# A change to a kernel

A Trainium2 kernel in Tile for eight cores. Each change is traced through the code before it is run; then its result is given, and at the end why.

## The inputs

From the reference program:

~~~python
kernel_name = 'mk_xattn_ffn_d1_seqx_r2_02179f'
~~~

The reference program's inputs, by name, type and shape, before any split over the cores:

~~~text
x: bfloat16 [32, 512, 512]
ctx_1024: bfloat16 [32, 512, 512]
L0_xattn_Wq: bfloat16 [512, 512]
L0_xattn_bq: bfloat16 [512]
L0_xattn_Wk: bfloat16 [512, 512]
L0_xattn_bk: bfloat16 [512]
L0_xattn_Wv: bfloat16 [512, 512]
L0_xattn_bv: bfloat16 [512]
L0_ffn_W: bfloat16 [512, 512]
L0_ffn_b: bfloat16 [512]
L0_ffn_lora_down: bfloat16 [4, 100]
L0_ffn_lora_up: bfloat16 [50, 4]
L0_ffn_down_aux: bfloat16 [100, 512]
L0_ffn_up_aux: bfloat16 [512, 50]
~~~

## The kernel

This version passes the check below.

~~~python
from concourse import mybir
from concourse.bass import MemoryType
from concourse.libnrt import PhysicalAddress, logical_to_physical_core_id
from concourse.masks import make_identity
from concourse.replica_groups import get_dma_mask_from_physical
P = 128
D = 512
T = 4
NB = 4
EPS = 1e-5
BF = mybir.dt.bfloat16
F32 = mybir.dt.float32
ALU = mybir.AluOpType
ACTF = mybir.ActivationFunctionType
AX = mybir.AxisListType.X
GROUP = [list(range(8))]
def input_shard_spec():
    sh = (("core_a", "core_b", "hbm"), None, None)
    return {"x": sh, "ctx_1024": sh}
def kernel(tc, ins, outs):
    nc = tc.nc
    x, ctx = ins["x"], ins["ctx_1024"]
    V, S, PE, G = nc.vector, nc.scalar, nc.tensor, nc.gpsimd
    outv = outs[0].rearrange("(r b) (t p) d -> b t p r d", b=NB, p=P)
    def tiled(ap):
        return ap.rearrange("(t p) d -> p t d", p=P)
    with (
        tc.sbuf_pool(name="const", bufs=1) as cst,
        tc.tile_pool(name="dr", bufs=1, space=MemoryType.DRAM) as dr,
        tc.sbuf_pool(name="work", bufs=2) as wk,
        tc.sbuf_pool(name="small", bufs=4) as sm,
        tc.psum_pool(name="mm", bufs=6) as pmm,
        tc.psum_pool(name="tp", bufs=2) as ptp,
    ):
        recv_d = dr.tile([2, 7, P, T * D], BF, name="recv_d")
        recv = cst.tile([P, 7, 2, T * D], BF, name="recv")
        xs = [cst.tile([P, T, D], BF, name=f"x{b}") for b in range(NB)]
        xb = [cst.tile([P, T, D], BF, name=f"xb{b}") for b in range(NB)]
        cs = [wk.tile([P, T, D], BF, name="cs") for b in range(NB)]
        wq = cst.tile([P, T, D], BF, name="wq")
        wkk = cst.tile([P, T, D], BF, name="wkk")
        wvT = cst.tile([P, T, D], BF, name="wvT")
        wvn = cst.tile([P, T, D], BF, name="wvn")
        wfn = cst.tile([P, T, D], BF, name="wfn")
        m_sb = cst.tile([P, T, D], BF, name="m_sb")
        wfT = cst.tile([P, T, D], BF, name="wfT")
        ident = cst.tile([P, P], BF, name="ident")
        bv_bc = cst.tile([P, D], BF, name="bv_bc")
        b_bc = cst.tile([P, D], BF, name="b_bc")
        bq_c = cst.tile([P, T], BF, name="bq_c")
        c_col = cst.tile([P, T], F32, name="c_col")
        ldT = cst.tile([100, 4], BF, name="ldT")
        lup = cst.tile([50, 4], BF, name="lup")
        dax = cst.tile([100, D], BF, name="dax")
        uax = cst.tile([P, T, 50], BF, name="uax")
        uaxT = cst.tile([50, D], BF, name="uaxT")
        t1 = cst.tile([4, D], BF, name="t1")
        t2 = cst.tile([4, D], BF, name="t2")
        eps_c = cst.tile([P, 1], F32, name="eps_c")
        junk = cst.tile([P, D], BF, name="junk")
        S.preload_act_table_set("natural_log_exp_and_others")
        wqv, wkv = tiled(ins["L0_xattn_Wq"]), tiled(ins["L0_xattn_Wk"])
        V.memset(junk[:], 0.0)
        for h in (0, 2):
            nc.sync.dma_start(wq[:, h:h + 2, :], wqv[:, h:h + 2, :])
            nc.sync.dma_start(wkk[:, h:h + 2, :], wkv[:, h:h + 2, :])
        nc.sync.dma_start(cs[0][:], tiled(ctx[0]))
        nc.sync.dma_start(wvn[:], tiled(ins["L0_xattn_Wv"]))
        nc.sync.dma_start(xs[0][:], tiled(x[0]))
        with nc.allow_non_contiguous_dma(reason="small"):
            nc.sync.dma_start(bq_c[:], ins["L0_xattn_bq"].rearrange("(t p) -> p t", p=P))
            nc.sync.dma_start(ldT[:], ins["L0_ffn_lora_down"].rearrange("r d -> d r"))
        nc.sync.dma_start(dax[:], ins["L0_ffn_down_aux"][:])
        nc.sync.dma_start(lup[:], ins["L0_ffn_lora_up"][:])
        nc.sync.dma_start(uax[:], tiled(ins["L0_ffn_up_aux"]))
        nc.sync.dma_start(wfn[:], tiled(ins["L0_ffn_W"]))
        nc.sync.dma_start(cs[1][:], tiled(ctx[1]))
        nc.sync.dma_start(xs[1][:], tiled(x[1]))
        nc.sync.dma_start(bv_bc[:], ins["L0_xattn_bv"][:].partition_broadcast(P))
        nc.sync.dma_start(b_bc[:], ins["L0_ffn_b"][:].partition_broadcast(P))
        for b in range(2, NB):
            nc.sync.dma_start(cs[b][:], tiled(ctx[b]))
            nc.sync.dma_start(xs[b][:], tiled(x[b]))
        V.memset(eps_c[:], EPS)
        make_identity(nc, ident[:])
        for b in range(NB):
            for t in range(T):
                G.tensor_add(xb[b][:, t, :], xs[b][:, t, :], bv_bc[:])
        def land(b, s):
            return recv_d[b, s] if b < 2 else recv[:, s, b - 2, :]
        def center_rows(dst, src):
            st = sm.tile([P, 6], F32, name="stw")
            mv = sm.tile([P, 2], F32, name="mvw")
            V.bn_stats(st[:], src)
            V.bn_aggr(mv[:], st[:])
            V.tensor_scalar(dst, src, mv[:, 0:1], None, ALU.subtract)
        def prep_m():
            pss = [pmm.tile([P, D], F32, name="mm") for _ in range(T)]
            for e in range(T):
                for dt in range(T):
                    PE.matmul(pss[dt][:], wq[:, e, dt * P:(dt + 1) * P], wkk[:, e, :], start=e == 0, stop=e == T - 1)
            for dt in range(T):
                if dt % 2:
                    V.tensor_copy(m_sb[:, dt, :], pss[dt][:])
                else:
                    S.copy(m_sb[:, dt, :], pss[dt][:])
            ps = pmm.tile([P, D], F32, name="mm")
            for dt in range(T):
                for e in range(T):
                    PE.matmul(ps[:, dt:dt + 1], wkk[:, e, dt * P:(dt + 1) * P], bq_c[:, e:e + 1], start=e == 0, stop=e == T - 1)
            V.tensor_copy(c_col[:], ps[:, 0:T])
        def warm():
            ps = pmm.tile([P, D], F32, name="mm")
            for _ in range(7):
                PE.matmul(ps[:], junk[:, 0:P], junk[:], start=True, stop=True)
        def u_f0():
            tp = ptp.tile([P, 2, T, P], BF, name="tp")
            for t in range(T):
                PE.transpose(tp[0:50, 0, t, :], uax[:, t, :], ident[:])
            S.copy(uaxT[:].rearrange("p (t n) -> p t n", t=T), tp[0:50, 0, :, :])
            ps = pmm.tile([P, D], F32, name="mm")
            PE.matmul(ps[0:4, :], ldT[:], dax[:], start=True, stop=True)
            S.copy(t1[:], ps[0:4, :])
        def u_f1():
            ps = pmm.tile([P, D], F32, name="mm")
            PE.matmul(ps[0:4, :], lup[:], uaxT[:], start=True, stop=True)
            S.copy(t2[:], ps[0:4, :])
        def u_fw(t):
            ps = pmm.tile([P, D], F32, name="mm")
            PE.matmul(ps[:], t2[:, t * P:(t + 1) * P], t1[:], start=True, stop=True)
            we = wk.tile([P, D], F32, name="we")
            V.tensor_add(we[:], ps[:], wfn[:, t, :])
            center_rows(wq[:, t, :], we[:])
        def transpose_pair(dst, src, t0, eng):
            tp = ptp.tile([P, 2, T, P], BF, name="tp")
            for j in range(2):
                for k in range(T):
                    PE.transpose(tp[:, j, k, :], src[:, t0 + j, k * P:(k + 1) * P], ident[:])
            o = dst[:, :, t0 * P:(t0 + 2) * P].rearrange("p k (j n) -> p j k n", j=2)
            if eng is V:
                V.tensor_copy(o, tp[:])
            else:
                S.copy(o, tp[:])
        def transpose_tile(dst, src, t):
            tp = ptp.tile([P, T, P], BF, name="tp")
            for k in range(T):
                PE.transpose(tp[:, k, :], src[:, t, k * P:(k + 1) * P], ident[:])
            S.copy(dst[:, :, t * P:(t + 1) * P], tp[:])
        def stats1(b):
            mv = sm.tile([P, T, 2], F32, name="mva")
            for t in range(T):
                st = sm.tile([P, 6], F32, name="sta")
                V.bn_stats(st[:], xs[b][:, t, :])
                V.bn_aggr(mv[:, t, :], st[:])
            rstd = sm.tile([P, T], F32, name="rstda")
            S.activation(rstd[:], mv[:, :, 1], ACTF.Ln, bias=eps_c[:])
            S.activation(rstd[:], rstd[:], ACTF.Exp, scale=-0.5)
            xn = wk.tile([P, T, D], BF, name="xn", bufs=1)
            for t in range(T):
                V.tensor_scalar(xn[:, t, :], xs[b][:, t, :], mv[:, t, 0:1], rstd[:, t:t + 1], ALU.subtract, ALU.mult)
            return xn
        st_b = [dict() for _ in range(NB)]
        def u_ln(b):
            st_b[b]["xn"] = stats1(b)
        def u_ct(b, t0):
            if t0 == 0:
                st_b[b]["cT"] = wk.tile([P, T, D], BF, name="cT")
            transpose_pair(st_b[b]["cT"], cs[b], t0, S if t0 else V)
        def u_xt(b, t0):
            if t0 == 0:
                st_b[b]["xT"] = wk.tile([P, T, D], BF, name="xT")
            transpose_pair(st_b[b]["xT"], st_b[b]["xn"], t0, S if t0 else V)
        def u_v(b, t):
            if t == 0:
                st_b[b]["v"] = wk.tile([P, T, D], BF, name="v")
            ps = mm4(st_b[b]["cT"], t, wvT)
            S.copy(st_b[b]["v"][:, t, :], ps[:])
        def u_q(b, e):
            if e == 0:
                st_b[b]["qT"] = wk.tile([P, T, D], BF, name="qT")
            ps = mm4(m_sb, e, st_b[b]["xT"])
            V.tensor_scalar(st_b[b]["qT"][:, e, :], ps[:], c_col[:, e:e + 1], None, ALU.add)
        def mm4(lhs, t, rhs):
            ps = pmm.tile([P, D], F32, name="mm")
            for k in range(T):
                PE.matmul(ps[:], lhs[:, k, t * P:(t + 1) * P], rhs[:, k, :], start=k == 0, stop=k == T - 1)
            return ps
        def u_s(b, t):
            d = st_b[b]
            if t == 0:
                for n in ("p", "pT", "x1", "x1T"):
                    d[n] = wk.tile([P, T, D], BF, name=n)
            ps = mm4(d["qT"], t, d["cT"])
            nm = sm.tile([P, 1], F32, name="nm")
            V.reduce_max(nm[:], ps[:], AX, negate=True)
            rs = sm.tile([P, 1], F32, name="rs")
            ri = d["ri", t] = sm.tile([P, 1], F32, name="ri")
            S.activation(d["p"][:, t, :], ps[:], ACTF.Exp, bias=nm[:], accum_out=rs[:])
            V.reciprocal(ri[:], rs[:])
        def u_pt(b, t):
            transpose_tile(st_b[b]["pT"], st_b[b]["p"], t)
        def u_av(b, t):
            d = st_b[b]
            ps = mm4(d["pT"], t, d["v"])
            x1 = d["x1"]
            sx = sm.tile([P, 1], F32, name="sx")
            V.scalar_tensor_tensor(x1[:, t, :], ps[:], d["ri", t][:], xb[b][:, t, :], ALU.mult, ALU.add, accum_out=sx[:])
            nmean = sm.tile([P, 1], F32, name="nmean")
            V.tensor_scalar(nmean[:], sx[:], -1.0 / D, None, ALU.mult)
            ss = sm.tile([P, 1], F32, name="ss")
            d["nmean", t], d["ss", t] = nmean, ss
        def u_x1t(b, t):
            d = st_b[b]
            transpose_tile(d["x1T"], d["x1"], t)
            ss = d["ss", t]
            S.activation(junk[:], d["x1"][:, t, :], ACTF.Square, bias=d["nmean", t][:], accum_out=ss[:])
            r2 = d["r2", t] = sm.tile([P, 1], F32, name="r2")
            S.activation(r2[:], ss[:], ACTF.Ln, bias=eps_c[:], scale=1.0 / D)
            S.activation(r2[:], r2[:], ACTF.Exp, scale=-0.5)
            x1b = d["x1b", t] = wk.tile([P, D], BF, name="x1b")
            V.tensor_add(x1b[:], d["x1"][:, t, :], b_bc[:])
        def u_ffn(b, t):
            d = st_b[b]
            ps = mm4(d["x1T"], t, wfT)
            V.scalar_tensor_tensor(xb[b][:, t, :], ps[:], d["r2", t][:], d["x1b", t][:], ALU.mult, ALU.add)
        def go(f, j):
            if 0 <= j < NB * T:
                f(j // T, j % T)
        def slot(i, fill_a, fill_b):
            go(u_pt, i)
            go(u_x1t, i - 1)
            go(u_s, i + 1)
            for f in fill_a:
                f()
            go(u_av, i)
            go(u_ffn, i - 1)
            for f in fill_b:
                f()
        def front(b):
            if b >= NB:
                return [([], [])] * T
            return [
                ([lambda: u_ln(b), lambda: u_ct(b, 0)], [lambda: u_ct(b, 2), lambda: u_v(b, 0)]),
                ([lambda: u_v(b, 1), lambda: u_xt(b, 0)], [lambda: u_v(b, 2), lambda: u_xt(b, 2)]),
                ([lambda: u_v(b, 3), lambda: u_q(b, 0)], [lambda: u_q(b, 1)]),
                ([lambda: u_q(b, 2)], [lambda: u_q(b, 3)]),
            ]
        warm()
        prep_m()
        u_ct(0, 0)
        u_ct(0, 2)
        transpose_pair(wvT, wvn, 0, V)
        transpose_pair(wvT, wvn, 2, S)
        u_ln(0)
        u_v(0, 0)
        u_v(0, 1)
        u_xt(0, 0)
        u_f0()
        u_v(0, 2)
        u_xt(0, 2)
        u_f1()
        u_v(0, 3)
        for t in range(T):
            u_q(0, t)
            u_fw(t)
        u_s(0, 0)
        fr = front(1)
        for f in fr[0][0] + fr[0][1]:
            f()
        transpose_pair(wfT, wq, 0, V)
        transpose_pair(wfT, wq, 2, S)
        for b in range(NB):
            nf = front(b + 2)
            for t in range(T):
                slot(b * T + t, *(fr[t + 1] if t < T - 1 else nf[0]))
            fr = nf
        slot(NB * T, [], [])
        pieces = [(b, t) for b in range(NB) for t in range(T)]
        with tc.collective(replica_groups=GROUP, shared_outs=[recv[:], recv_d[:]], sems=len(pieces)) as cc:
            for arm in tc.SwitchCoreId([mybir.EngineType.Pool, mybir.EngineType.SP], n=128):
                lg = arm.logical
                r = lg % 8
                root = logical_to_physical_core_id(lg - r, arm.node_id_4)
                if r:
                    dst = PhysicalAddress.from_phys(root, node_id=arm.node_id_4)
                    mask = get_dma_mask_from_physical(int(arm) % 128, root)
                    mask = sum(1 << i for i in [i for i in range(16) if mask >> i & 1][:8])
                    for i, (b, t) in enumerate(pieces):
                        cc.remote_dma(
                            land(b, r - 1)[:, t * D:(t + 1) * D], xb[b][:, t, :],
                            remote_sem=cc.sems[i], pid=dst.pnc, routing_id=dst.rid, dma_engine_mask=mask,
                        )
                else:
                    cc.wait_entry_barrier(synchronizes=[recv[:], recv_d[:]])
                    for i, (b, t) in enumerate(pieces):
                        nc.sync.dma_start(outv[b, t, :, 0, :], xb[b][:, t, :])
                        cols = slice(t * D, (t + 1) * D)
                        got = recv_d[b][:, :, cols] if b < 2 else recv[:, :, b - 2, cols]
                        cc.wait_inc(cc.sems[i], 7 * 8, acquire=[got])
                        src = got.rearrange("s p d -> p s d") if b < 2 else got
                        nc.sync.dma_start(outv[b, t, :, 1:8, :], src)
~~~

## The check

Each version is built for the chip and then run in the instruction-level simulator with its race detector on. The run must end, and the outputs must be finite and agree with the reference within bounds. A version can fail by a data race, a semaphore race, a deadlock, NaN or inf, wrong values, a read of memory that it has not written, or a refusal by the build. The simulator fills memory that was never written with NaN and refuses most reads of bytes that still belong to an earlier tile. Tile gives a tile its slot at its first write; tiles of one tag take their slots in the order in which the code first writes them, while other ready work may be reordered; a deadlock over slots is found when the kernel is built.

## Change 1, to the kernel above

~~~diff
--- before.py
+++ after.py
@@ -6,6 +6,8 @@
 P = 128
 D = 512
 T = 4
+R = 8
+C = D // R
 NB = 4
 EPS = 1e-5
 BF = mybir.dt.bfloat16
@@ -15,8 +17,14 @@
 AX = mybir.AxisListType.X
 GROUP = [list(range(8))]
 def input_shard_spec():
-    sh = (("core_a", "core_b", "hbm"), None, None)
-    return {"x": sh, "ctx_1024": sh}
+    every = ("core_a", "core_b", "hbm")
+    return {
+        "x": (every, None, None),
+        "ctx_1024": (every, None, None),
+        "L0_xattn_Wk": (None, every),
+        "L0_ffn_W": (every, None),
+        "L0_ffn_up_aux": (every, None),
+    }
 def kernel(tc, ins, outs):
     nc = tc.nc
     x, ctx = ins["x"], ins["ctx_1024"]
@@ -38,12 +46,15 @@
         xb = [cst.tile([P, T, D], BF, name=f"xb{b}") for b in range(NB)]
         cs = [wk.tile([P, T, D], BF, name="cs") for b in range(NB)]
         wq = cst.tile([P, T, D], BF, name="wq")
-        wkk = cst.tile([P, T, D], BF, name="wkk")
+        wks = cst.tile([P, T, C], BF, name="wks")
         wvT = cst.tile([P, T, D], BF, name="wvT")
         wvn = cst.tile([P, T, D], BF, name="wvn")
-        wfn = cst.tile([P, T, D], BF, name="wfn")
-        m_sb = cst.tile([P, T, D], BF, name="m_sb")
-        wfT = cst.tile([P, T, D], BF, name="wfT")
+        wfs = cst.tile([C, D], BF, name="wfs")
+        wcs = cst.tile([C, D], BF, name="wcs")
+        m_own = cst.tile([P, T * C + 2], BF, name="m_own")
+        m_all = cst.tile([P, R, T * C + 2], BF, name="m_all")
+        wf_own = cst.tile([P, T * C], BF, name="wf_own")
+        wf_all = cst.tile([P, R, T * C], BF, name="wf_all")
         ident = cst.tile([P, P], BF, name="ident")
         bv_bc = cst.tile([P, D], BF, name="bv_bc")
         b_bc = cst.tile([P, D], BF, name="b_bc")
@@ -52,28 +63,27 @@
         ldT = cst.tile([100, 4], BF, name="ldT")
         lup = cst.tile([50, 4], BF, name="lup")
         dax = cst.tile([100, D], BF, name="dax")
-        uax = cst.tile([P, T, 50], BF, name="uax")
-        uaxT = cst.tile([50, D], BF, name="uaxT")
+        uas = cst.tile([C, 50], BF, name="uas")
+        uasT = cst.tile([50, C], BF, name="uasT")
         t1 = cst.tile([4, D], BF, name="t1")
-        t2 = cst.tile([4, D], BF, name="t2")
+        t2 = cst.tile([4, C], BF, name="t2")
         eps_c = cst.tile([P, 1], F32, name="eps_c")
         junk = cst.tile([P, D], BF, name="junk")
         S.preload_act_table_set("natural_log_exp_and_others")
-        wqv, wkv = tiled(ins["L0_xattn_Wq"]), tiled(ins["L0_xattn_Wk"])
         V.memset(junk[:], 0.0)
-        for h in (0, 2):
-            nc.sync.dma_start(wq[:, h:h + 2, :], wqv[:, h:h + 2, :])
-            nc.sync.dma_start(wkk[:, h:h + 2, :], wkv[:, h:h + 2, :])
+        nc.sync.dma_start(wq[:], tiled(ins["L0_xattn_Wq"]))
+        with nc.allow_non_contiguous_dma(reason="small"):
+            nc.scalar.dma_start(wks[:], tiled(ins["L0_xattn_Wk"]))
+            nc.scalar.dma_start(bq_c[:], ins["L0_xattn_bq"].rearrange("(t p) -> p t", p=P))
         nc.sync.dma_start(cs[0][:], tiled(ctx[0]))
         nc.sync.dma_start(wvn[:], tiled(ins["L0_xattn_Wv"]))
         nc.sync.dma_start(xs[0][:], tiled(x[0]))
         with nc.allow_non_contiguous_dma(reason="small"):
-            nc.sync.dma_start(bq_c[:], ins["L0_xattn_bq"].rearrange("(t p) -> p t", p=P))
             nc.sync.dma_start(ldT[:], ins["L0_ffn_lora_down"].rearrange("r d -> d r"))
         nc.sync.dma_start(dax[:], ins["L0_ffn_down_aux"][:])
         nc.sync.dma_start(lup[:], ins["L0_ffn_lora_up"][:])
-        nc.sync.dma_start(uax[:], tiled(ins["L0_ffn_up_aux"]))
-        nc.sync.dma_start(wfn[:], tiled(ins["L0_ffn_W"]))
+        nc.sync.dma_start(uas[:], ins["L0_ffn_up_aux"][:])
+        nc.sync.dma_start(wfs[:], ins["L0_ffn_W"][:])
         nc.sync.dma_start(cs[1][:], tiled(ctx[1]))
         nc.sync.dma_start(xs[1][:], tiled(x[1]))
         nc.sync.dma_start(bv_bc[:], ins["L0_xattn_bv"][:].partition_broadcast(P))
@@ -83,54 +93,57 @@
             nc.sync.dma_start(xs[b][:], tiled(x[b]))
         V.memset(eps_c[:], EPS)
         make_identity(nc, ident[:])
-        for b in range(NB):
-            for t in range(T):
-                G.tensor_add(xb[b][:, t, :], xs[b][:, t, :], bv_bc[:])
         def land(b, s):
             return recv_d[b, s] if b < 2 else recv[:, s, b - 2, :]
-        def center_rows(dst, src):
-            st = sm.tile([P, 6], F32, name="stw")
-            mv = sm.tile([P, 2], F32, name="mvw")
-            V.bn_stats(st[:], src)
-            V.bn_aggr(mv[:], st[:])
-            V.tensor_scalar(dst, src, mv[:, 0:1], None, ALU.subtract)
         def prep_m():
-            pss = [pmm.tile([P, D], F32, name="mm") for _ in range(T)]
-            for e in range(T):
-                for dt in range(T):
-                    PE.matmul(pss[dt][:], wq[:, e, dt * P:(dt + 1) * P], wkk[:, e, :], start=e == 0, stop=e == T - 1)
-            for dt in range(T):
-                if dt % 2:
-                    V.tensor_copy(m_sb[:, dt, :], pss[dt][:])
-                else:
-                    S.copy(m_sb[:, dt, :], pss[dt][:])
             ps = pmm.tile([P, D], F32, name="mm")
             for dt in range(T):
                 for e in range(T):
-                    PE.matmul(ps[:, dt:dt + 1], wkk[:, e, dt * P:(dt + 1) * P], bq_c[:, e:e + 1], start=e == 0, stop=e == T - 1)
-            V.tensor_copy(c_col[:], ps[:, 0:T])
+                    PE.matmul(ps[:, dt * C:(dt + 1) * C], wq[:, e, dt * P:(dt + 1) * P], wks[:, e, :], start=e == 0, stop=e == T - 1)
+            for h in range(2):
+                for e in range(T):
+                    PE.matmul(ps[h * C:(h + 1) * C, T * C:T * C + 1], wks[:, e, :], bq_c[:, e:e + 1], start=e == 0, stop=e == T - 1)
+            S.copy(m_own[:, 0:T * C], ps[:, 0:T * C])
+            S.copy(m_own[:, T * C:].bitcast(F32), ps[:, T * C:T * C + 1])
         def warm():
             ps = pmm.tile([P, D], F32, name="mm")
             for _ in range(7):
                 PE.matmul(ps[:], junk[:, 0:P], junk[:], start=True, stop=True)
-        def u_f0():
+        def prep_f():
             tp = ptp.tile([P, 2, T, P], BF, name="tp")
-            for t in range(T):
-                PE.transpose(tp[0:50, 0, t, :], uax[:, t, :], ident[:])
-            S.copy(uaxT[:].rearrange("p (t n) -> p t n", t=T), tp[0:50, 0, :, :])
+            PE.transpose(tp[0:50, 0, 0, 0:C], uas[:], ident[0:C, 0:C])
+            S.copy(uasT[:], tp[0:50, 0, 0, 0:C])
             ps = pmm.tile([P, D], F32, name="mm")
             PE.matmul(ps[0:4, :], ldT[:], dax[:], start=True, stop=True)
-            S.copy(t1[:], ps[0:4, :])
-        def u_f1():
-            ps = pmm.tile([P, D], F32, name="mm")
-            PE.matmul(ps[0:4, :], lup[:], uaxT[:], start=True, stop=True)
-            S.copy(t2[:], ps[0:4, :])
-        def u_fw(t):
-            ps = pmm.tile([P, D], F32, name="mm")
-            PE.matmul(ps[:], t2[:, t * P:(t + 1) * P], t1[:], start=True, stop=True)
-            we = wk.tile([P, D], F32, name="we")
-            V.tensor_add(we[:], ps[:], wfn[:, t, :])
-            center_rows(wq[:, t, :], we[:])
+            V.tensor_copy(t1[:], ps[0:4, :])
+            ps = pmm.tile([P, D], F32, name="mm")
+            PE.matmul(ps[0:4, 0:C], lup[:], uasT[:], start=True, stop=True)
+            S.copy(t2[:], ps[0:4, 0:C])
+            ps = pmm.tile([P, D], F32, name="mm")
+            PE.matmul(ps[0:C, :], t2[:], t1[:], start=True, stop=True)
+            we = wk.tile([C, D], F32, name="we", bufs=1)
+            V.tensor_add(we[:], ps[0:C, :], wfs[:])
+            st = sm.tile([C, 6], F32, name="stw")
+            mv = sm.tile([C, 2], F32, name="mvw")
+            V.bn_stats(st[:], we[:])
+            V.bn_aggr(mv[:], st[:])
+            V.tensor_scalar(wcs[:], we[:], mv[:, 0:1], None, ALU.subtract)
+            tp = ptp.tile([P, 2, T, P], BF, name="tp")
+            for k in range(T):
+                PE.transpose(tp[:, 0, k, 0:C], wcs[:, k * P:(k + 1) * P], ident[0:C, 0:C])
+            S.copy(wf_own[:].rearrange("p (k c) -> p k c", k=T), tp[:, 0, :, 0:C])
+        def gather():
+            with tc.collective(replica_groups=GROUP, shared_outs=[m_all[:], wf_all[:]], sems=2) as cc:
+                for sem, every, own in zip(cc.sems, (m_all, wf_all), (m_own, wf_own)):
+                    cc.remote_dma_broadcast_einops(every[:], own[:], remote_sem=sem, repeat="R p f -> S p R f")
+                for sem, every in zip(cc.sems, (m_all, wf_all)):
+                    cc.wait_inc(sem, 16, acquire=[every[:]])
+            for h in range(2):
+                half = slice(h * C, (h + 1) * C)
+                V.tensor_copy(c_col[half, :], m_all[half, h::2, T * C:].bitcast(F32)[:, :, 0])
+            for b in range(NB):
+                for t in range(T):
+                    G.tensor_add(xb[b][:, t, :], xs[b][:, t, :], bv_bc[:])
         def transpose_pair(dst, src, t0, eng):
             tp = ptp.tile([P, 2, T, P], BF, name="tp")
             for j in range(2):
@@ -178,7 +191,9 @@
         def u_q(b, e):
             if e == 0:
                 st_b[b]["qT"] = wk.tile([P, T, D], BF, name="qT")
-            ps = mm4(m_sb, e, st_b[b]["xT"])
+            ps = pmm.tile([P, D], F32, name="mm")
+            for k in range(T):
+                PE.matmul(ps[:], m_all[:, 2 * e:2 * e + 2, k * C:(k + 1) * C], st_b[b]["xT"][:, k, :], start=k == 0, stop=k == T - 1)
             V.tensor_scalar(st_b[b]["qT"][:, e, :], ps[:], c_col[:, e:e + 1], None, ALU.add)
         def mm4(lhs, t, rhs):
             ps = pmm.tile([P, D], F32, name="mm")
@@ -221,7 +236,9 @@
             V.tensor_add(x1b[:], d["x1"][:, t, :], b_bc[:])
         def u_ffn(b, t):
             d = st_b[b]
-            ps = mm4(d["x1T"], t, wfT)
+            ps = pmm.tile([P, D], F32, name="mm")
+            for k in range(T):
+                PE.matmul(ps[:], d["x1T"][:, k, t * P:(t + 1) * P], wf_all[:, :, k * C:(k + 1) * C], start=k == 0, stop=k == T - 1)
             V.scalar_tensor_tensor(xb[b][:, t, :], ps[:], d["r2", t][:], d["x1b", t][:], ALU.mult, ALU.add)
         def go(f, j):
             if 0 <= j < NB * T:
@@ -254,21 +271,18 @@
         u_ln(0)
         u_v(0, 0)
         u_v(0, 1)
+        prep_f()
+        gather()
         u_xt(0, 0)
-        u_f0()
         u_v(0, 2)
         u_xt(0, 2)
-        u_f1()
         u_v(0, 3)
         for t in range(T):
             u_q(0, t)
-            u_fw(t)
         u_s(0, 0)
         fr = front(1)
         for f in fr[0][0] + fr[0][1]:
             f()
-        transpose_pair(wfT, wq, 0, V)
-        transpose_pair(wfT, wq, 2, S)
         for b in range(NB):
             nf = front(b + 2)
             for t in range(T):
~~~

### Trace

1. Hunks in order.
 - Constants `R = 8`, `C = 64`.
 - `input_shard_spec`: Wk sharded by columns ([512, 64] a core), ffn_W and up_aux by rows ([64, 512], [64, 50]).
 - Tiles: `wkk, wfn, m_sb, wfT, uax, uaxT` go; `wks, wfs, wcs, m_own, m_all, wf_own, wf_all, uas, uasT` come; `t2` shrinks.
 - Loads: `wq` in one DMA, `wks` and `bq_c` on the scalar queue, `uas` and `wfs` on sync.
 - The `G.tensor_add` loop for `xb` moves into `gather`; `center_rows` goes.
 - `prep_m`: one PSUM tile, columns 0..256, then two copies into `m_own`.
 - `prep_f` replaces `u_f0`, `u_f1`, `u_fw`; tags `tp`, `mm`, `we` (bufs=1), `stw`, `mvw`.
 - `gather`: a second collective with 2 semaphores, then `c_col` and `xb`.
 - `u_q` and `u_ffn` read `m_all` and `wf_all`.
 - Schedule: `prep_f(); gather()` after `u_v(0, 1)`; the `wfT` transposes go.

2. Shapes of the loads. `wks[:]` is [128, 4, 64] and `tiled(Wk)` of [512, 64] is [128, 4, 64]. `uas` [64, 50] and `wfs` [64, 512] match their shards. The runs of `wks` are 128 bytes, slow but contiguous. Closed.

3. `prep_m` product. For dt = 0, e = 0..3 the output is `ps[:, 0:64]`; for dt = 3 it is `ps[:, 192:256]`. Does a later `start` destroy an earlier group? Each group finishes its four matmuls before the next starts. The Trainium skill's PSUM page says that `first_mm` clears the bits over the bank and leaves the data readable. Sums 0..255 therefore survive.

4. The bias groups. `ps[h * C:(h + 1) * C, T * C:T * C + 1]` puts h = 0 on partitions 0-63 and h = 1 on 64-127, column 256. Stationary `wks[:, e, :]` has 64 columns, so M = 64 fits both. Start partition 64 is a permitted column tile, and K = 128 means a single row tile, so no two row tiles meet in the bank. The groups run one after the other on disjoint quadrants. Column 256 is full on all 128 partitions. Closed.

5. `m_own` copies. Columns 0..255 go to bf16. `m_own[:, T * C:].bitcast(F32)` is two bf16 at byte 512, one aligned fp32 word, fed from an fp32 PSUM column. Row length is 516 bytes, so rank slices in `m_all` begin at 516r, also a multiple of 4. All 258 elements are written before the send. Could the low half of the fp32 look like a bf16 NaN? Some bit patterns do. The broadcast moves `m_own` to `m_all` with equal dtypes, and no arithmetic reads columns 256-257 as bf16: `u_q` stops at 4 * 64 = 256. Whether a finiteness check looks at a DMA's payload is not shown; a small risk is kept.

6. `c_col`. For h = 1, `m_all[64:128, 1::2, 256:]` takes ranks 1, 3, 5, 7. At e = 2 this is rank 5, partition 64 + j, which holds c for column 5 * 64 + j = 320 + j. The needed index is e * 128 + p = 256 + 64 + j = 320 + j. For h = 0, e = 3: rank 6, 384 + j, as needed. Input and output both start at partition 64, or both at 0. The strided bitcast has rank step 2 * 516 bytes = 258 words and a word-aligned offset. `c_col` is fully written before `u_q(0, 0)`.

7. `u_q`. Stationary `m_all[:, 2 * e:2 * e + 2, k * C:(k + 1) * C]` is [128, 2, 64], 128 columns. Rank r slice k holds rows k * 128 + p of M and columns r * 64 + c. At e = 1, ranks 2 and 3 give columns 128..255; the old `m_sb[:, k, e * P:...]` gave the same. Is a two-run stationary operand legal? Partitions come from dim 0 and the later dims are element steps along the partition (258 and 1), which the operand encoding has room for. Closed by that.

8. `prep_f`. The transpose of `uas` [64, 50] with a 64 x 64 identity gives [50, 64], an even count from an aligned start. `lup` [50, 4] with `uasT` [50, 64] gives [4, 64]; `t2` [4, 64] with `t1` [4, 512] gives [64, 512]. `we` adds one PSUM and one SBUF input. Row statistics run along the free dim, so owning whole rows keeps the centering exact. Is any never-written PSUM read? The second `tp` writes `tp[:, 0, k, 0:C]` for k = 0..3 and the copy reads exactly `tp[:, 0, :, 0:C]`. Closed. Each slot release follows its copy; `we` with bufs=1 is allocated once.

9. `u_ffn`. `wf_all[p, r, k * 64 + c]` is Wf[r * 64 + c, k * 128 + p]. The moving operand [128, 8, 64] is 512 columns in row order, one bank. It equals the removed `wfT[:, k, :]`. For k = 3 columns are 192..255. Closed.

10. The semaphores. `wait_inc(sem, 16)` per buffer against 7 * 8 in the final collective, where a send over 8 engines gives 8. Is 16 right? If a broadcast splits 16 engines over 8 destinations, each destination receives 2 from each of 8 senders: 16. The helper's engine split is not printed, so this agrees with the visible arithmetic but is not proved. Could one send meet the other's wait? The two buffers use separate semaphores, one increment stream each, so no.

11. Entry and order. Could a peer write `m_all` early? Nothing else writes or reads `m_all` or `wf_all` before `gather`, and both are in `shared_outs`. There is no explicit `wait_entry_barrier`. In the passing final collective only the root, which sends nothing, calls it, while senders call `remote_dma` alone; here every core sends. How the sender's own barrier is built is not printed. Reads follow `acquire=[every[:]]`.

12. Deadlock. Both broadcasts are issued before either wait. `m_own` needs `wq`, `wks`, `bq_c`; `wf_own` needs loads that stand on sync before `cs[2]`, the first load to wait for a slot. That wait needs only `u_ct(0, *)`, which does not use gathered data. The moved `xb` additions need `xs` and `bv_bc`, and their first reader is `u_av(0, 0)`. No cycle is found.

13. Rank order. Shards use the same axis tuple as `x`, whose order already matches `lg % 8` in the output. `R` in `repeat="R p f -> S p R f"` must follow the group order `list(range(8))`; nothing printed contradicts it.

14. Space and last collective. Four 4 KiB weight tiles leave and about 12 KiB arrives, so SBUF shrinks. The last collective keeps its own buffers.

15. Weighing. No fault was found in layout, PSUM groups or readiness. The riskiest new access is the read of `m_all` after the broadcast, closed by `cc.wait_inc(sem, 16, acquire=[every[:]])` if each sender contributes 2. What remains is the unseen helper. The forecast is a pass.

Verdict before the run: it passes the check (chance of passing: 75 in 100).

### Result

The version was refused by the build.

~~~text
AssertionError: matmul: the stationary operand (lhsT) lowers to [[2064, 128], [258, 2], [1, 64]], which must be a [K, M] pattern with exactly one free dimension (got 3 dims including the partition dim); slice or rearrange lhsT so its free dims merge (the compiler back end: "RHS AP can only have one free dimension")
~~~

## Trying a fix

The build refuses the stationary operand of the matmul in `u_q`, `m_all[:, 2 * e:2 * e + 2, k * C:(k + 1) * C]`. An `m_all` row is 8 * 258 = 2064 elements, so [2064, 128] is the partition dim, [258, 2] steps over two ranks and [1, 64] runs along one slice. Since 258 is not 64, the two free dims cannot merge, and only one is permitted. The change set this off by replacing `mm4(m_sb, e, ...)`. The repair must supply a stationary operand with exactly one free dimension. One copy after the gather puts rank r, slice k at `m_sb[:, k, r * C:(r + 1) * C]` and leaves the sharded product and broadcast as they are; splitting every `u_q` matmul would also do. In `u_ffn`, `wf_all` is the moving operand, and the other stationary slices have one free dim.

~~~diff
--- before.py
+++ after.py
@@ -54,4 +54,5 @@
         m_own = cst.tile([P, T * C + 2], BF, name="m_own")
         m_all = cst.tile([P, R, T * C + 2], BF, name="m_all")
+        m_sb = cst.tile([P, T, D], BF, name="m_sb")
         wf_own = cst.tile([P, T * C], BF, name="wf_own")
         wf_all = cst.tile([P, R, T * C], BF, name="wf_all")
@@ -142,4 +143,5 @@
                 half = slice(h * C, (h + 1) * C)
                 V.tensor_copy(c_col[half, :], m_all[half, h::2, T * C:].bitcast(F32)[:, :, 0])
+            V.tensor_copy(m_sb[:].rearrange("p k (r c) -> p r k c", r=R), m_all[:, :, 0:T * C].rearrange("p r (k c) -> p r k c", k=T))
             for b in range(NB):
                 for t in range(T):
@@ -192,7 +194,5 @@
             if e == 0:
                 st_b[b]["qT"] = wk.tile([P, T, D], BF, name="qT")
-            ps = pmm.tile([P, D], F32, name="mm")
-            for k in range(T):
-                PE.matmul(ps[:], m_all[:, 2 * e:2 * e + 2, k * C:(k + 1) * C], st_b[b]["xT"][:, k, :], start=k == 0, stop=k == T - 1)
+            ps = mm4(m_sb, e, st_b[b]["xT"])
             V.tensor_scalar(st_b[b]["qT"][:, e, :], ps[:], c_col[:, e:e + 1], None, ALU.add)
         def mm4(lhs, t, rhs):
~~~

`mm4` now reads `m_sb[:, k, e * P:(e + 1) * P]`, one run of 128, in the column order of the original kernel. The copy has three free dims on each side, like `transpose_pair`, and skips the two bias columns. It adds 4 KiB per partition, less than the change released on balance. What remains is a hidden fault: the moving operand [128, 8, 64] against a flat output in `u_ffn`, or the first collective, which has never run. Chance of passing: 77 in 100.

The patched version produced NaN or inf.

~~~text
concourse.bass_interp.WorkerFailure: Worker process crashed during simulation: 3 (exit code 1)
Worker 3 raised bass_rust.NonfiniteError: m_own_131 has 2 nan elements, 0.006056201550387597%
~~~

### A second try, on top of the first

The first fault is gone: the build passes, and one that it hid now shows. Worker 3 reports `m_own` with 2 NaN elements, 0.006056% of its 128 * 258 = 33024. Step 5 named this risk. The added `S.copy(m_own[:, T * C:].bitcast(F32), ...)` stores an fp32 bias in two bf16 columns. Its low half is raw mantissa, and where bits 7 to 14 are all ones it reads as a bf16 NaN or inf, as likely happened on two partitions. This repair puts real bf16 numbers there and keeps most of the precision. Column 256 now takes the rounded bias, column 257 the remainder, and the receiver adds the two in fp32. The `bitcast` of `m_all`, which reads those bits back as fp32, is changed with it. Rounding alone would lose bits; a third broadcast would be a larger change.

~~~diff
--- before.py
+++ after.py
@@ -105,6 +105,8 @@
                 for e in range(T):
                     PE.matmul(ps[h * C:(h + 1) * C, T * C:T * C + 1], wks[:, e, :], bq_c[:, e:e + 1], start=e == 0, stop=e == T - 1)
-            S.copy(m_own[:, 0:T * C], ps[:, 0:T * C])
-            S.copy(m_own[:, T * C:].bitcast(F32), ps[:, T * C:T * C + 1])
+            S.copy(m_own[:, 0:T * C + 1], ps[:, 0:T * C + 1])
+            neg = sm.tile([P, 1], F32, name="neg")
+            V.tensor_scalar(neg[:], m_own[:, T * C:T * C + 1], -1.0, None, ALU.mult)
+            V.tensor_add(m_own[:, T * C + 1:T * C + 2], ps[:, T * C:T * C + 1], neg[:])
         def warm():
             ps = pmm.tile([P, D], F32, name="mm")
@@ -142,5 +144,5 @@
             for h in range(2):
                 half = slice(h * C, (h + 1) * C)
-                V.tensor_copy(c_col[half, :], m_all[half, h::2, T * C:].bitcast(F32)[:, :, 0])
+                V.tensor_add(c_col[half, :], m_all[half, h::2, T * C], m_all[half, h::2, T * C + 1])
             V.tensor_copy(m_sb[:].rearrange("p k (r c) -> p r k c", r=R), m_all[:, :, 0:T * C].rearrange("p r (k c) -> p r k c", k=T))
             for b in range(NB):
~~~

Every element of `m_own` is now a finite bf16 value, and the two parts give back about 16 bits of the bias. `neg` takes a few bytes in `small`. Both inputs of each receiver addition start at the same partition, 0 or 64, and all operations have printed forms. The build already accepted `u_ffn`. The remaining risk is the first collective, whose arrival counts and ordering against peers the stopped run may not have tested. Chance of passing: 80 in 100.

The patched version passed the check.

The pass confirms both repairs together, in the simulator only and not on a chip: the copied `m_sb` operand builds, and the two bf16 bias columns are finite. The first repair was also run alone: it got past the build and then met the NaN. The bias repair was never run without the first. The bias repair only quiets the finiteness check: before it, the broadcast copied the fp32 bits between equal dtypes and `c_col` read them back as fp32, so the bias was not wrong. The patch cures the build fault and keeps the sharded product and the broadcast. It gives up the exact fp32 bias and adds a full-matrix copy after the gather. The printed code shows no other place to mend.

## Why change 1 failed

The build's own message decides the first fault: a stationary operand must have exactly one free dimension. Before the change, `mm4(m_sb, e, ...)` passed one contiguous run of 128. The second fault follows from the simulator's check for nonfinite values, which judged `m_own` as bf16; fp32 bits stored there need not form finite bf16 numbers, even though no matmul reads them.

On a chip. The build refuses this version, so no program exists and nothing reaches a chip.

The trace in hindsight. Step 7 met the place and closed it wrongly: it took what "the operand encoding has room for" as the rule for lhsT and never asked what the build accepts as a stationary operand. The step had already written down the element steps, 258 and 1, beside a slice of 64 columns.

Step 9's pattern is on the moving side. `wf_all[:, :, k * C:(k + 1) * C]` stays in the patched version and passes, so the two operands needed separate checks.

Step 5 asked the right question about the low half and kept "a small risk"; the first try's run then met it.

Step 12's "before either wait" rests on a wrong picture: `wait_inc` only announces a count and holds no engine; this core's later accesses of `every` wait for it. Its conclusion stands. Step 10's count is right: each pushing sender adds 2 to every receiver, 16 in all.

To carry over. When a matmul's stationary operand becomes a slice across gathered ranks, write out its [step, count] pairs and check that the free dims merge into one; a multi-dim pattern on the moving operand does not show that lhsT may have one. When fp32 bits ride in a bf16 tile, expect a finiteness check to read them as bf16.
